# A change to a kernel

A Trainium2 kernel in raw Bass. Each change is traced through the code before it is run; then its result is given, and at the end why.

## The inputs

From the reference program:

~~~python
kernel_name = 'mk_adaln_d1_jaxref_r8_807a4a'
~~~

The reference program's inputs, by name, type and shape:

~~~text
L0_attn_x: float32 [16, 256, 128]
L0_attn_W_Q: float32 [128, 128]
L0_attn_W_K: float32 [128, 128]
L0_attn_W_V: float32 [128, 128]
L0_attn_W_O: float32 [128, 128]
L0_ffn_ln_w: float32 [128]
L0_ffn_Wg: float32 [128, 8]
L0_ffn_bg: float32 [8]
L0_ffn_W1a: float32 [8, 128, 512]
L0_ffn_b1a: float32 [8, 512]
L0_ffn_W1b: float32 [8, 128, 512]
L0_ffn_b1b: float32 [8, 512]
L0_ffn_W2: float32 [8, 512, 128]
L0_ffn_b2: float32 [8, 128]
L0_c: float32 [16, 128]
L0_wmod: float32 [128, 768]
~~~

## The kernel

This version passes the check below. Parts that the changes do not touch are left out, as marked.

~~~python
from contextlib import ExitStack
import numpy as np
import concourse.bass as bass
from concourse import mybir
F32 = mybir.dt.float32
F16 = mybir.dt.float16
BF16 = mybir.dt.bfloat16
I32 = mybir.dt.int32
U32 = mybir.dt.uint32
ALU = mybir.AluOpType
ACT = mybir.ActivationFunctionType
AX = mybir.AxisListType
P = 128
B, S, D = 16, 256, 128
H, DK = 16, 8
E, K, F = 8, 2, 512
NS = S // P
HG = 4
SLOT = P // HG
FB = F // P
TS = 256
# ... lines 22 to 26 left out
ROWW = D + 4
W_IDX, W_WGT = D, D + 1
NOUT = B * S * K
CHUNK = F // NS
# ... lines 31 to 34 left out
ROW = S // 4
NC = S // ROW
PAIRS = 2
BY_QUERY = [(0, 0, (0, 1, 2, 3)), (0, 1, (0, 1, 2, 3)), (1, 0, (0, 1, 2, 3)), (0, 2, (0, 1)), (0, 2, (2, 3)), (0, 3, (0, 1)),
            (0, 3, (2, 3)), (1, 1, (0, 1, 2, 3)), (1, 2, (0, 1)), (1, 2, (2, 3)), (1, 3, (0, 1)), (1, 3, (2, 3))]
LAST_QUERY = (6, 11)
NQ = len(BY_QUERY)
# ... lines 42 to 44 left out
AT_CHUNK = {(c, n): FIRST_COL[u] + at for u, unit in enumerate(BY_KEY) for c, n, at in unit}
C_COS, C_SIN, C_E, C_BASE, C_TOK, C_POW, C_EXP, C_J = 0, 8, 24, 32, 40, 44, 48, 50
# ... lines 47 to 49 left out
        self.sem, self.names = sem, names.split()
    def after(self, n, name):
        return times(n, len(self.names), self.names.index(name) + 1)
def times(n, k, c=0):
    if isinstance(n, int):
        return n * k + c
    m, r, unroll = n
    return m * (unroll * k) + (r * k + c)
def plus(n, by):
    if isinstance(n, int):
        return n + by
    m, r, unroll = n
    return m + (r + by) // unroll, (r + by) % unroll, unroll
def due(count):
    return not isinstance(count, int) or count > 0
def build(nc, x_in, wq, wk, wv, wo, ln_w, wg, bg, w1a, b1a, w1b, b1b, w2, b2, c_in, wmod, const32,
          const16, constb, dummy_in, out):
    ctx = ExitStack()
    with ctx:
# ... lines 69 to 72 left out
        def steps(name, names):
            return Steps(sem(name), names)
# ... lines 75 to 78 left out
        c16 = sb("c16", [P, 3, P], F16)
        cb = sb("cb", [P, 2 * ROW], BF16)
        ident32 = sb("ident32", [P, P])
        ident16, before16, ones16 = c16[:, 0, :], c16[:, 1, :], c16[:, 2, :]
# ... lines 83 to 104 left out
        mv = sb("mv", [P, 2, NS, 2])
        ve = sb("ve", [P, 2, NS])
        rstd = sb("rstd", [P, 2, NS])
        xhat0 = sb("xhat0", [P, NS, D])
# ... lines 109 to 141 left out
        den = sb("den", [P, NS])
        rank = sb("rank", [P, NS, E])
        filled = sb("filled", [P, E])
        at_e = sb("at_e", [P, NS, K, E])
        pos_f = sb("pos_f", [P, NS, K])
        pos_i = sb("pos_i", [P, 2, NS, K], I32)
        tok = c32[:, C_TOK:C_TOK + K * NS].rearrange("p (k s) -> p k s", s=NS)
        send = sb("send", [P, 2, K, NS, ROWW])
# ... lines 150 to 158 left out
        xt = sb("xt", [P, 2, 2, TS], F16)
        hh = sb("hh", [P, 2, FB, TS], F16)
        hl = sb("hl", [P, 2, FB, TS], F16)
        yb = sb("yb", [P, 2, NS, D])
# ... lines 163 to 174 left out
        banks = [ctx.enter_context(nc.psum_tensor(f"bank{i}", [P, 512], F32)) for i in range(8)]
        row_bank, col_bank = banks[0:2], banks[2:4]
        o_bank, chain_a, chain_b, tail_bank = banks[4:8]
        chain_b16 = chain_b[:].bitcast(F16)
# ... lines 179 to 194 left out
        vecn = steps("vecn", "stats0 stats1 aggr0 aggr1 xhat0 xhat1")
# ... lines 196 to 200 left out
        rows_ready, max_ready = sem("rows_ready"), sem("max_ready")
# ... lines 202 to 209 left out
        vec3b = steps("vec3b", "stats0 stats1 aggr0 aggr1 xhat0 xhat1 ms")
# ... lines 211 to 213 left out
        act3b = steps("act3b", "sq0 sq1")
        act_xn = steps("act_xn", "xn_t xn_hi")
        gap_exp = sem("gap_exp")
        act_place = steps("act_place", "copy")
# ... lines 218 to 224 stand in the diff
        padded = sem("padded")
        g_arrived = [sem(f"g_arrived{r}") for r in range(4)]
        named = steps("named", "number weight")
        pe_x = sem("pe_x")
        act_x = sem("act_x")
        pe_ab, act_silu, vec_h, act_hh, vec_hl = sem("pe_ab"), sem("act_silu"), sem("vec_h"), sem("act_hh"), sem("vec_hl")
        pe_y, vec_y, act_y = sem("pe_y"), sem("vec_y"), sem("act_y")
# ... lines 232 to 240 left out
        def norms_of(norm, routing):
            return slice(0 if norm else 1, 2 if routing else 1)
# ... lines 243 to 246 left out
        def experts_of(eng):
# ... lines 248 to 253 left out
            def read_next(j):
                m, r, _ = j
# ... lines 256 to 293 left out
        def _(sp):
# ... lines 295 to 311 left out
            def iteration(i, sending, placing, routing, closing, s2, s1, s0, norm):
# ... lines 313 to 321 left out
                if norm:
                    b = i + 3
                    par = b % 2
                    if due(b - 1):
                        sp.wait_ge(low_weights, b - 1)
                    sp.dma_start(wstage[:, par, 0, :], w1a_v[b // 2, par]).then_inc(wstage_in[par], 16)
                    sp.dma_start(wstage[:, par, 1, :], w1b_v[b // 2, par]).then_inc(wstage_in[par], 16)
                    sp.dma_start(wstage[:, par, 2, :].rearrange("p (c d) -> p c d", d=D), w2_v[b // 2, par]).then_inc(wstage_in[par], 16)
                if i == B - 1:
                    sp.wait_ge(early_table.sem, len(early_table.names))
                    sp.wait_ge(sent[0], 64 * ((EARLY_B + 1) // 2))
                    sp.wait_ge(sent[1], 64 * (EARLY_B // 2))
# ... lines 334 to 348 left out
            def load(j):
                r = j[1]
                if due(times(plus(j, -4), 1, 1)):
                    sp.wait_ge(pe_x, times(plus(j, -4), 1, 1))
# ... lines 353 to 364 left out
            def place_max(b, half):
                pair = pair_of(b, half)
                sp.wait_ge(max_turned, 2 * b + half + 1)
                for c in range(NC):
                    to = qk_t[2 * SLOT * pair + 3 * DK + c:2 * SLOT * pair + 2 * SLOT:SLOT, b % 3, 0:HG, :]
                    for n in range(2):
                        at = ROW * c + SLOT * n
# ... lines 372 to 384 left out
            def finish(n):
                m, r, _ = n
# ... lines 387 to 393 left out
        def _(pool):
# ... lines 395 to 406 left out
                pool.wait_ge(vec_place.sem, vec_place.after(b, "pos_i"))
# ... lines 408 to 411 left out
            def iteration(i, sending, placing, routing, closing, s2, s1, s0, norm):
                bn, b0, b1, bb, bs, bz = i + 3, i + 2, i + 1, i - 2, i - 3, i - 4
# ... lines 414 to 419 left out
                if s1:
                    at = slice(CHUNK * b1, CHUNK * b1 + CHUNK)
# ... lines 422 to 442 left out
                if routing:
                    par = bb % 2
# ... lines 445 to 469 left out
            def add_turned(b, s):
                pool.wait_ge(vec0.sem, vec0.after(b, f"sin{s}"))
                nc.gpsimd.tensor_tensor(turned[:, s], turn_c[:, s], turn_s[:, s], ALU.add).then_inc(pool0.sem, 1)
# ... lines 473 to 480 left out
            def name_rows(j):
                m, r, _ = j
# ... lines 483 to 486 left out
                nc.gpsimd.tensor_copy(number_of[:, r], g_in[:, r, :, W_IDX].bitcast(I32)).then_inc(named.sem, 1)
# ... lines 488 to 503 left out
            def finish(n):
                m, r, _ = n
                pool.wait_ge(y_back[r], times((m, 0, 1), 16, 16))
                if due(times(plus(n, -4), 1, 1)):
                    pool.wait_ge(vec_gate, times(plus(n, -4), 1, 1))
                nc.gpsimd.tensor_tensor(ysum[:, r], y_in[:, r, :, 0, :], y_in[:, r, :, 1, :], ALU.add).then_inc(pool_sum, 1)
            in_fours(pool, 0, B, finish)
        @block.scalar
        def _(act):
# ... lines 513 to 515 left out
            act.dma_start(c16[:], const16).then_inc(consts_in, 16)
# ... lines 517 to 521 left out
            nc.scalar.activation(w_t[:], banks[2][:].rearrange("p (n d) -> p n d", d=D), ACT.Copy).then_inc(setup_act.sem, 1)
            act.wait_ge(setup_vec.sem, 2)
            act.wait_ge(init_pool, 4)
            def iteration(i, sending, placing, routing, closing, s2, s1, s0, norm):
                b0, b1, ba, bb, bs = i + 2, i + 1, i - 1, i - 2, i - 3
# ... lines 527 to 529 left out
                if i == -1:
                    act.wait_ge(setup_pe.sem, 4)
                    nc.scalar.activation(b1_sb[:], o_bank[:, 0:2 * E * FB].rearrange("p (n c) -> p n c", n=2), ACT.Copy).then_inc(setup_act.sem, 1)
                for k in range(NK):
                    if i >= B:
                        tile_step(*tile_of(i, k))
                    if s2:
# ... lines 537 to 540 left out
                        nc.scalar.activation(probs[:, k // 3, first:end], col_bank[k % 2][:, 0:end - first], ACT.Exp, scale=SM_SCALE).then_inc(probs_ready, 1)
                    if closing:
                        if k == 5:
                            act.wait_ge(probs_used, HG * 2 * (ba + 1))
                            nc.scalar.activation(o_t[:, ba % 2], o_bank[:].rearrange("p (g t) -> p g t", t=S), ACT.Copy).then_inc(group_saved, 1)
                        if k == 11:
                            act.wait_ge(pe3a.sem, pe3a.after(ba, "on_t"))
                            nc.scalar.activation(on_sb[:], tail_bank[:, 0:S], ACT.Copy).then_inc(act3a.sem, 1)
                    if placing:
                        if k == 3:
                            act.wait_ge(pe3b.sem, pe3b.after(bs, "xn_t"))
                            nc.scalar.activation(xn_t[:], tail_bank[:, 0:S], ACT.Copy).then_inc(act_xn.sem, 1)
                            if due(64 * (bs // 2)):
                                act.wait_ge(sent[bs % 2], 64 * (bs // 2))
                            nc.scalar.activation(send[:, bs % 2, 0, :, 0:D].bitcast(F16)[:, :, 0:D], xn[:], ACT.Copy).then_inc(act_xn.sem, 1)
                        if k == 7:
                            act.wait_ge(low_xn, bs + 1)
                            nc.scalar.activation(send[:, bs % 2, 1, :, 0:D].bitcast(F16), send[:, bs % 2, 0, :, 0:D].bitcast(F16), ACT.Copy).then_inc(act_place.sem, 1)
                        if k == 9 and i < B:
                            act.wait_ge(vec3c.sem, vec3c.after(bs, "gap"))
# ... lines 561 to 565 left out
                    if s1 and k == 1:
# ... lines 567 to 569 left out
                        nc.scalar.activation(qk_t[:, b1 % 3, :, P:], chain_b16.rearrange("p (j t) -> p j t", t=P), ACT.Copy).then_inc(later_saved, 1)
                    if s0:
# ... lines 572 to 574 left out
                        if k == 8:
                            act.wait_ge(wstage_in[b0 % 2], 48 * (b0 // 2 + 1))
                            nc.scalar.activation(we_hi[:, :, CHUNK * b0:CHUNK * b0 + CHUNK], wstage[:, b0 % 2], ACT.Copy).then_inc(act0.sem, 1)
                        if k == 5:
                            act.wait_ge(v_ready, 2 * (b0 + 1))
                            if due(2 * HG * (b0 - 2)):
                                act.wait_ge(probs_used, 2 * HG * (b0 - 2))
                            for n in range(2):
                                rows_n = slice(ROW * n, ROW * n + ROW)
                                nc.scalar.activation(v_aug[rows_n, b0 % 3, :, :, :, 2 * DK * n:2 * DK * n + DK], tail_bank[rows_n, 0:S].rearrange("p (c j g w) -> p c j g w", j=HG, g=PAIRS, w=DK), ACT.Copy).then_inc(act0.sem, 1)
                        if k in (6, 7):
# ... lines 586 to 588 left out
                            nc.scalar.activation(slots[:, H:, 0:2, :], turned[:, t, H:].unsqueeze(2).broadcast_to([P, H, 2, DK]), ACT.Copy).then_inc(act0.sem, 1)
                        if k == 10:
                            act.wait_ge(pe0.sem, pe0.after(b0, "t0"))
                            if due(b0 - 2):
                                act.wait_ge(cols_ready, NK * (b0 - 2))
                            nc.scalar.activation(qk_t[:, b0 % 3, :, 0:P], chain_b16.rearrange("p (j t) -> p j t", t=P), ACT.Copy).then_inc(act0.sem, 1)
                if i == B - 1:
                    save_x(tile_number(0))
            def save_x(j):
# ... lines 598 to 604 stand in the diff
                    act.wait_ge(pe_y, times(plus(j, -2), 1, 1))
                nc.scalar.activation(hh[:, j[1] % 2, f], h32[:, f], ACT.Copy).then_inc(act_hh, 1)
            def weigh(j):
                r = j[1]
                if due(times((j[0], 0, 1), 32)):
                    act.wait_ge(y_sent[r], times((j[0], 0, 1), 32))
                act.wait_ge(vec_y, times(j, 1, 1))
                act.wait_ge(named.sem, named.after(j, "weight"))
                for s in range(NS):
                    nc.scalar.activation(y_sb[:, r, s], yb[:, r % 2, s], ACT.Copy, scale=weight_of[:, r, s:s + 1]).then_inc(act_y, 1)
            known_experts, read_next_experts, read_first_experts = experts_of(act)
            def tile_step(j, f, more=True):
                e = known_experts(j)[0]
                act.wait_ge(pe_ab, times(j, FB, f + 1))
                if due(times(plus(j, -1), FB, f + 1)):
                    act.wait_ge(vec_h, times(plus(j, -1), FB, f + 1))
                nc.scalar.activation(silu_a[:, f], banks[f][:, 0:TS], ACT.Silu, bias=b1_sb[:, 0, bass.ds(e * FB + f, 1)]).then_inc(act_silu, 1)
                if f == 1 and more:
                    save_x(plus(j, 1))
# ... lines 624 to 641 left out
            def store(n):
                m, r, _ = n
# ... lines 644 to 647 left out
        def _(vec):
# ... lines 649 to 656 left out
            def moments(b, vecs, st, mv):
                vec.wait_ge(vecs.sem, vecs.after(b, "stats1"))
                vec.nop(nofuse=True)
                for s in range(NS):
                    nc.vector.bn_aggr(mv[:, s], st[:, s]).then_inc(vecs.sem, 1)
            def variance(i, norm, routing):
                norms = norms_of(norm, routing)
                if norm:
                    vec.wait_ge(vecn.sem, vecn.after(i + 3, "aggr1"))
                if routing:
                    vec.wait_ge(vec3b.sem, vec3b.after(i - 2, "aggr1"))
                nc.vector.scalar_tensor_tensor(out=ve[:, norms], in0=mv[:, norms, :, 1], scalar=EPS_LN, in1=mv[:, norms, :, 1], op0=ALU.add, op1=ALU.max).then_inc(var_ready, 1)
            def normed(i, b, vecs, mv, rstd, xhat):
                vec.wait_ge(rstd_ready, i + 4)
                for s in range(NS):
                    nc.vector.tensor_scalar(xhat[:, s], x_sb[:, NS * b + s, :],
                                            mv[:, s, 0:1], rstd[:, s:s + 1], ALU.subtract, ALU.mult).then_inc(vecs.sem, 1)
# ... lines 674 to 690 left out
            def max_of(b, u):
                half, c, js = BY_QUERY[u]
                pair, seg = pair_of(b, half), ROW * (c + 1)
                vec.wait_ge(rows_ready, NQ * b + u + 1)
# ... lines 695 to 697 left out
                nc.vector.tensor_reduce(nmax[:, pair, js[0]:js[-1] + 1, 3 * DK + c], scores, AX.X, ALU.max, negate=True).then_inc(max_ready, 1)
            def turn_max(b, half):
                vec.wait_ge(max_ready, NQ * b + LAST_QUERY[half] + 1)
# ... lines 701 to 711 left out
            def gate_out(b):
                par = b % 2
                vec.wait_ge(pe_wo, b + 1)
                vec.wait_ge(mod_in[par], 16 * (b // 2 + 1))
                nc.vector.tensor_tensor(gated[:], tail_bank[:, 0:S].rearrange("p (s d) -> p s d", d=D),
                                        mod_b[:, par, 0:D].unsqueeze(1).broadcast_to([P, NS, D]), ALU.mult).then_inc(gated_ready, 1)
            def mean_square(b):
                vec.wait_ge(act3b.sem, act3b.after(b, "sq1"))
                nc.vector.tensor_scalar(ms[:], ssum[:], 1.0 / D, EPS_RMS, ALU.mult, ALU.add).then_inc(vec3b.sem, 1)
# ... lines 721 to 724 left out
            def route(b, part):
                if part == 0:
                    vec.wait_ge(pe3b.sem, pe3b.after(b, "logits"))
                    nc.vector.tensor_tensor(logits[:], chain_a[:, 0:NS * E].rearrange("p (s e) -> p s e", e=E),
                                            bg_sb[:].unsqueeze(1).broadcast_to([P, NS, E]), ALU.add).then_inc(logits_ready, 1)
# ... lines 730 to 738 left out
                if part == 2:
                    vec.wait_ge(vec3c.sem, vec3c.after(b, "idx1"))
                    nc.vector.tensor_tensor(chosen[:], c32[:, C_E:C_E + E].unsqueeze(1).unsqueeze(1).broadcast_to([P, NS, K, E]),
                                            top_i[:, :, 0:K].unsqueeze(3).broadcast_to([P, NS, K, E]), ALU.is_equal).then_inc(vec3c.sem, 1)
                    vec.wait_ge(vec3c.sem, vec3c.after(b, "chosen"))
                    nc.vector.tensor_tensor(member[:], chosen[:, :, 0], chosen[:, :, 1], ALU.add).then_inc(vec3c.sem, 1)
                    nc.vector.tensor_tensor(gap[:], top[:, :, 1], top[:, :, 0], ALU.subtract).then_inc(vec3c.sem, 1)
            def place(b):
                if b == EARLY_B:
                    vec.wait_ge(early_table.sem, early_table.after(0, "count"))
                vec.wait_ge(pe_rank.sem, pe_rank.after(b, "ranks"))
                nc.vector.tensor_tensor(rank[:], chain_a[:, 0:NS * E].rearrange("p (s e) -> p s e", e=E),
# ... lines 751 to 756 stand in the diff
                    vec.wait_ge(gap_exp, b + 1)
                    nc.vector.tensor_scalar(den[:], egap[:], 1.0, None, ALU.add).then_inc(vec_place.sem, 1)
# ... lines 759 to 771 stand in the diff
                bn, b0, b1, ba, bb, bs = i + 3, i + 2, i + 1, i - 1, i - 2, i - 3
                if i == -2:
                    set_up()
                if i == 0:
                    vec.wait_ge(moe_consts_in, 16 * N_MOE_CONST)
# ... lines 777 to 780 left out
                for k in range(NK):
# ... lines 782 to 787 left out
                    if norm:
                        if k == 2:
                            if bn == 0:
                                vec.wait_ge(x_in0, 16)
                            if bn == 2:
                                vec.wait_ge(x_in1, 16)
# ... lines 794 to 801 stand in the diff
                        if k == 3:
                            vec.wait_ge(pool3a.sem, pool3a.after(bb, "resid"))
                            statistics(bb, vec3b, st3)
                        if k == 4:
                            moments(bb, vec3b, st3, mv[:, 1])
                        if k == 6:
                            normed(i, bb, vec3b, mv[:, 1], rstd[:, 1], xhat3)
                        if k == 10:
                            mean_square(bb)
                    if (norm or routing) and k == 4:
                        variance(i, norm, routing)
                    if s0:
                        if k in (4, 5):
                            turn(b0, (4, 5).index(k))
                        if k in (6, 7):
# ... lines 817 to 822 stand in the diff
                        if k == 7:
                            route(bs, 0)
                            route(bs, 1)
                        if k == 8:
                            route(bs, 2)
                        if k == (10 if i < B else 11):
                            place(bs)
# ... lines 830 to 837 left out
            def set_up():
                vec.wait_ge(setup_pe.sem, 3)
                nc.vector.tensor_scalar(scale_in[:], banks[1][:, B:2 * B], 1.0, None, ALU.add).then_inc(setup_vec.sem, 1)
# ... lines 841 to 852 left out
                for n, g in ((0, 0), (1, 3)):
                    nc.vector.scalar_tensor_tensor(out=gate[:, g], in0=h_s[0:B, n, :], scalar=-1.0, in1=gated[0:B, n, :], op0=ALU.add, op1=ALU.mult).then_inc(setup_vec.sem, 1)
                nc.vector.tensor_scalar(gate[:, 2], gate[:, 2], 1.0, None, ALU.add).then_inc(setup_vec.sem, 1)
                vec.wait_ge(consts_in, 16 * N_CONST)
                nc.vector.tensor_copy(filled[:], c32[:, C_BASE:C_BASE + E]).then_inc(init_vec, 1)
# ... lines 858 to 860 left out
            def count_early():
                nc.vector.memset(tab[:], 0.0).then_inc(early_table.sem, 1)
                vec.wait_ge(early_table.sem, early_table.after(0, "clear"))
                vec.wait_ge(vec_place.sem, vec_place.after(EARLY_B - 1, "filled"))
                nc.vector.tensor_tensor(count[:, each], filled[:], base, ALU.subtract).then_inc(early_table.sem, 1)
            def full_tiles(steps):
# ... lines 867 to 869 left out
                nc.vector.tensor_scalar(tab_i[:, 1], tab_i[:, 1], TS.bit_length() - 1, None, ALU.logical_shift_right).then_inc(steps.sem, 1)
# ... lines 871 to 873 left out
            def passed(steps, first, end):
# ... lines 875 to 879 left out
                nc.vector.tensor_reduce(tj[:, 0, 0:n], cmp_j[:, 0:n], AX.X, ALU.add).then_inc(steps.sem, 1)
            def offsets(steps, first, end):
# ... lines 882 to 885 left out
                nc.vector.tensor_reduce(tj[:, 1, 0:n], cmp_j[:, 0:n], AX.X, ALU.add).then_inc(steps.sem, 1)
            def first_rows(steps, first, end):
                n = end - first
                vec.wait_ge(steps.sem, steps.after(0, "offset"))
                nc.vector.scalar_tensor_tensor(out=tj[:, 2, 0:n], in0=iota[:, 0:n], scalar=float(TS), in1=tj[:, 1, 0:n], op0=ALU.mult, op1=ALU.add).then_inc(steps.sem, 1)
                vec.wait_ge(steps.sem, steps.after(0, "row0"))
                nc.vector.tensor_scalar(tj[:, 3, 0:n], tj[:, 2, 0:n], -float(REGION), float(E * REGION), ALU.add, ALU.min).then_inc(steps.sem, 1)
                vec.wait_ge(steps.sem, steps.after(0, "row"))
                nc.vector.tensor_copy(tile_row[:, first:end], tj[:, 3, 0:n]).then_inc(steps.sem, 1)
            def experts(steps, first, end):
                n = end - first
                vec.wait_ge(steps.sem, steps.after(0, "row_i"))
                nc.vector.tensor_scalar(tj[:, 4, 0:n], tj[:, 0, 0:n], -1.0, float(E - 1), ALU.add, ALU.min).then_inc(steps.sem, 1)
                vec.wait_ge(steps.sem, steps.after(0, "expert"))
                nc.vector.tensor_copy(tile_e[:, first:end], tj[:, 4, 0:n]).then_inc(steps.sem, 1)
            def first_tiles():
# ... lines 902 to 905 left out
                nc.vector.tensor_scalar(weight[:, padded_each], tiles[:, padded_each], -float(TS), float(REGION), ALU.mult, ALU.add).then_inc(steps.sem, 1)
                nc.vector.tensor_tensor_scan(ends[:, padded_each], tiles[:, padded_each], zero[:, padded_each], 0.0, ALU.add, ALU.add).then_inc(steps.sem, 1)
# ... lines 908 to 911 left out
                nc.vector.scalar_tensor_tensor(out=left[:, each], in0=tiles[:, each], scalar=float(EARLY), in1=ends[:, each], op0=ALU.add, op1=ALU.subtract).then_inc(steps.sem, 1)
                vec.wait_ge(steps.sem, steps.after(0, "left"))
                nc.vector.scalar_tensor_tensor(out=done[:, each], in0=left[:, each], scalar=0.0, in1=tiles[:, each], op0=ALU.max, op1=ALU.min).then_inc(steps.sem, 1)
            def last_tiles(k):
                steps = last_table
                if k == 0:
                    vec.wait_ge(early_table.sem, len(early_table.names))
                    vec.wait_ge(vec_place.sem, vec_place.after(B - 1, "filled"))
                    nc.vector.tensor_copy(tab_i[:, 0], filled[:]).then_inc(steps.sem, 1)
                    nc.vector.scalar_tensor_tensor(out=count[:, each], in0=filled[:], scalar=float(TS - 1), in1=base, op0=ALU.add, op1=ALU.subtract).then_inc(steps.sem, 1)
# ... lines 922 to 927 left out
                if k == 3:
                    vec.wait_ge(steps.sem, steps.after(0, "left"))
                    nc.vector.tensor_tensor_scan(ends[:, padded_each], left[:, padded_each], zero[:, padded_each], 0.0, ALU.add, ALU.add).then_inc(steps.sem, 1)
# ... lines 931 to 933 left out
                if k == 4:
                    vec.wait_ge(steps.sem, steps.after(0, "net"))
                    nc.vector.tensor_scalar(weight[:, padded_each], net[:, padded_each], float(TS), float(REGION), ALU.mult, ALU.add).then_inc(steps.sem, 1)
# ... lines 937 to 948 left out
            def tile_step(j, f):
                e, _, before_last = known_experts(j)
                finished = due(times(plus(j, -1), 1))
                if f == 0 and finished:
                    bias_out(plus(j, -2), before_last)
                vec.wait_ge(act_silu, times(j, FB, f + 1))
                if due(times(plus(j, -1), FB, f + 1)):
                    vec.wait_ge(vec_hl, times(plus(j, -1), FB, f + 1))
                nc.vector.scalar_tensor_tensor(out=h32[:, f], in0=banks[f][:, TS:2 * TS], scalar=b1_sb[:, 1, bass.ds(e * FB + f, 1)],
                                               in1=silu_a[:, f], op0=ALU.add, op1=ALU.mult).then_inc(vec_h, 1)
# ... lines 959 to 964 left out
            def tile(j):
                e, last, _ = known_experts(j)
                for f in range(FB):
                    tile_step(j, f)
                return e, last
            def bias_out(j, e):
# ... lines 971 to 978 stand in the diff
                tile(tile_number(n))
            in_fours(vec, EARLY, NT - 1, tile)
            e, last = tile(tile_number(NT - 1))
            bias_out(tile_number(NT - 2), last)
            bias_out(tile_number(NT - 1), e)
            vec.wait_ge(gb_in, 16)
            def finish(n):
                m, r, _ = n
# ... lines 987 to 989 left out
                if due(times((m, 0, 1), 16)):
                    vec.wait_ge(out_done[r], times((m, 0, 1), 16))
                nc.vector.tensor_tensor(res[:, r], ygate[:, r], x_sb[:, bass.ds(times(n, NS), NS), :], ALU.add).then_inc(vec_res, 1)
            in_fours(vec, 0, B, finish)
        @block.tensor
        def _(pe):
            mm = nc.tensor.matmul
# ... lines 997 to 1002 left out
            pe.wait_ge(wmod_in_sem, 16)
            pe.wait_ge(setup_act.sem, 1)
            for n in range(2):
                mm(banks[1][:, B * n:B * n + B], wmod_sb[:, D * n:D * n + D], silu_c[:], start=(n == 0), stop=True, skip_group_check=True)
# ... lines 1007 to 1012 stand in the diff
                    t = nc.tensor.transpose(o_bank[:, E * FB * n:E * FB * (n + 1)], b1_rows[:, n, :], ident32[0:E * FB, 0:E * FB])
                t.then_inc(setup_pe.sem, 1)
            def project(b):
                for s in range(NS):
                    t = mm(chain_b[:, S * s:S * s + S], ht32[:, P * s:P * s + P], w_t[:, 0:2, :].rearrange("p n d -> p (n d)"), start=(s == 0), stop=True, skip_group_check=True)
                t.then_inc(pe0.sem, 1)
            def project_values(b):
                columns = w_t[:, 2].rearrange("p (j g n w) -> p j g n w", g=PAIRS, n=2, w=DK)
                for c in range(NC):
                    for n in range(2):
                        o = tail_bank[ROW * n:ROW * n + ROW, ROW * c:ROW * c + ROW].rearrange("p (j g w) -> p j g w", g=PAIRS, w=DK)
                        t = mm(o, ht32[:, ROW * c:ROW * c + ROW], columns[:, :, :, n, :], start=(c == 0), stop=True, skip_group_check=True)
                        if c == NC - 1:
                            t.then_inc(v_ready, 1)
            def turn_tile(b, s):
                tok_q = qk_tok[:, b % 2, s].rearrange("p (j g) w -> p j (g w)", g=HG)
                for j in range(2 * HG):
                    t = nc.tensor.transpose(chain_b16[:, P * j:P * j + P], tok_q[:, j, :], ident16)
                return t
            def scores_by_query(b, u):
# ... lines 1033 to 1038 left out
                if due(NQ * b + u - 1):
                    pe.wait_ge(max_ready, NQ * b + u - 1)
# ... lines 1041 to 1046 left out
            def mask_by_query(u):
                _, c, js = BY_QUERY[u]
                seg = ROW * (c + 1)
                last_keys = row_bank[u % 2][:, 0:seg * len(js)].rearrange("p (j t) -> p j t", t=seg)[:, :, seg - ROW:]
                mm(last_keys, ident16, mask_q.unsqueeze(1).broadcast_to([P, len(js), ROW]), start=False, stop=True, skip_group_check=True).then_inc(rows_ready, 1)
# ... lines 1052 to 1063 left out
            def mask_by_key(k):
# ... lines 1065 to 1072 left out
                mm(firsts, ident16, mask, start=False, stop=True, skip_group_check=True).then_inc(cols_ready, 1)
            def values(b, half, chunks):
# ... lines 1075 to 1078 left out
                for c in chunks:
                    for j in range(HG):
                        at = AT_CHUNK[c, j % 2]
# ... lines 1082 to 1085 left out
            def out_rows(b):
                pe.wait_ge(group_saved, b + 1)
                for s in range(NS):
                    for g in range(PAIRS):
                        at = P * (PAIRS * s + g)
                        t = nc.tensor.transpose(tail_bank[:, at:at + P], o_t[:, b % 2, g, P * s:P * s + P], ident32[:])
                t.then_inc(pe3a.sem, 1)
            def ranks(b):
# ... lines 1094 to 1098 left out
                mm(chain_a[:, 2 * E:3 * E], ones16, member[:, 1], start=False, stop=True, skip_group_check=True).then_inc(pe_rank.sem, 1)
            def iteration(i, sending, placing, routing, closing, s2, s1, s0, norm):
                b0, b1, ba, bb, bs = i + 2, i + 1, i - 1, i - 2, i - 3
# ... lines 1102 to 1108 left out
                for k in range(NK):
                    if i >= B:
                        if (i, k) == (B, 0):
                            pe.wait_ge(max_ready, NQ * B)
# ... lines 1113 to 1115 left out
                    if s1:
                        scores_by_query(b1, k)
                    if s2:
                        scores_by_key(i, k)
                    if s1:
# ... lines 1121 to 1126 stand in the diff
                            pe.wait_ge(act0.sem, act0.after(b0 - 1, "h32"))
                        if 0 <= bs - 1 < B:
                            pe.wait_ge(vec_place.sem, vec_place.after(bs - 1, "filled"))
                        for s in range(NS):
                            t = nc.tensor.transpose(chain_a[:, P * s:P * s + P], xhat0[:, s], ident32[:])
# ... lines 1132 to 1137 left out
                    if routing and k == 1:
                        pe.wait_ge(act3a.sem, act3a.after(bb, "on_sb"))
                        for s in range(NS):
                            at = slice(P * s, P * s + P)
                            t = mm(tail_bank[:, at], on_sb[:, at], w_t[:, 3], start=(s == 0), stop=True, skip_group_check=True)
                        t.then_inc(pe_wo, 1)
                    if closing and k == 2:
                        values(ba, 1, (0,))
                    if closing and k == 4:
                        values(ba, 1, (1, 2, 3))
# ... lines 1148 to 1153 stand in the diff
                        project(b0)
                    if placing and k == 3:
                        if routing:
                            pe.wait_ge(gated_ready, bb + 1)
                        pe.wait_ge(vec_xn.sem, vec_xn.after(bs, "xn1"))
                        for s in range(NS):
                            t = nc.tensor.transpose(tail_bank[:, P * s:P * s + P], xn[:, s], ident32[:])
                        t.then_inc(pe3b.sem, 1)
                    if s0 and k == 5:
                        if placing:
                            pe.wait_ge(act_xn.sem, act_xn.after(bs, "xn_t"))
# ... lines 1165 to 1170 stand in the diff
                            pe.wait_ge(act0.sem, act0.after(b0, "h32"))
                        for s in range(NS):
                            t = mm(chain_a[:, E * s:E * s + E], xn_t[:, P * s:P * s + P], wg_sb[:], start=(s == 0), stop=True, skip_group_check=True)
                        t.then_inc(pe3b.sem, 1)
# ... lines 1175 to 1182 left out
                    if placing and k == (10 if i < B else 11):
                        pe.wait_ge(logits_ready, bs + 1)
                        ranks(bs)
# ... lines 1186 to 1189 left out
                    if closing and k == 11:
                        pe.wait_ge(vec3a.sem, vec3a.after(ba, "on"))
                        for s in range(NS):
                            t = nc.tensor.transpose(tail_bank[:, P * s:P * s + P], o_n[:, s], ident32[:])
                        t.then_inc(pe3a.sem, 1)
                if i == B - 1:
                    pe.wait_ge(later_saved, B)
                    turn_rows(tile_number(0))
# ... lines 1198 to 1206 stand in the diff
                        t = nc.tensor.transpose(o[:, TS * h + P * s:TS * h + P * s + P], words[:, D * h:D * h + D], ident16)
                t.then_inc(pe_x, 1)
            known_experts, read_next_experts, read_first_experts = experts_of(pe)
            def tile_step(j, f, more=True):
                e, last, _ = known_experts(j)
                x_hi, x_lo = xt[:, j[1] % 2, 0, :], xt[:, j[1] % 2, 1, :]
                if f == 0:
                    pe.wait_ge(act_x, times(j, 1, 1))
                if due(times(plus(j, -1), FB, f + 1)):
                    pe.wait_ge(vec_h, times(plus(j, -1), FB, f + 1))
                at = bass.ds(e * F + f * P, P)
                for n in range(2):
                    o = banks[f][:, TS * n:TS * n + TS]
                    mm(o, we_hi[:, n, at], x_hi, start=(n == 0), stop=False, skip_group_check=True)
                    mm(o, we_hi[:, n, at], x_lo, start=False, stop=False, skip_group_check=True)
                    t = mm(o, we_lo[:, n, at], x_hi, start=False, stop=True, skip_group_check=True)
                t.then_inc(pe_ab, 1)
                if f == 1 and more:
                    turn_rows(plus(j, 1))
                if f == FB - 1:
                    if due(times(j, 1)):
                        project_out(plus(j, -1), last)
                    read_next_experts(j)
            def tile(j, more=True):
                e = known_experts(j)[0]
                for f in range(FB):
                    tile_step(j, f, more)
                return e
# ... lines 1235 to 1245 stand in the diff
                        o = y[:, D * s:D * s + D]
                        tok_s = slice(P * s, P * s + P)
                        mm(o, hh[:, par, f, tok_s], we_hi[:, 2, at], start=(s == 0 and f == 0), stop=False, skip_group_check=True)
                        mm(o, hh[:, par, f, tok_s], we_lo[:, 2, at], start=False, stop=False, skip_group_check=True)
                        t = mm(o, hl[:, par, f, tok_s], we_hi[:, 2, at], start=False, stop=(f == FB - 1), skip_group_check=True)
# ... lines 1251 to 1256 left out
def constants():
# ... lines 1258 to 1274 left out
    c16 = np.stack([np.eye(P), p[:, None] < p[None, :], np.ones((P, P))], 1).astype(np.float16)
# ... lines 1276 to 1283 left out
def kernel(**inputs):
# ... lines 1285 to 1289 left out
    c, c16, masks, dummy = constants()
# ... lines 1291 to 1300 left out
~~~

## The check

Each version is built for the chip and then run in the instruction-level simulator with its race detector on. The run must end, and the outputs must be finite and agree with the reference within bounds. A version can fail by a data race, a semaphore race, a deadlock, NaN or inf, wrong values, a read of memory that it has not written, or a refusal by the build. The simulator fills memory that was never written with NaN and refuses most reads of bytes that still belong to an earlier tile.

## Change 1, to the kernel above

~~~diff
--- before.py
+++ after.py
@@ -218,7 +218,7 @@
         pool3b = steps("pool3b", "scaled shifted rms")
         low_xn = sem("low_xn")
         pe_rank = steps("pe_rank", "ranks")
-        vec_place = steps("vec_place", "rank filled den at w1 pos_f tok w2 pos_i")
+        vec_place = steps("vec_place", "tok rank filled den at w1 pos_f w2 pos_i")
         sent = [sem("sent0"), sem("sent1")]
         early_table = steps("early_table", "clear count count_i tiles_i tiles weight sum cmp e part offset row0 row row_i expert expert_i left done")
         last_table = steps("last_table", "ends count count_i tiles_i tiles left sum next net weight cmp e part offset row0 row row_i expert expert_i")
@@ -598,7 +598,7 @@
                 act.wait_ge(pe_x, times(j, 1, 1))
                 if due(times(plus(j, -2), FB, FB)):
                     act.wait_ge(pe_ab, times(plus(j, -2), FB, FB))
-                nc.scalar.activation(xt[:, j[1] % 2], chain_b16[:, 0:2 * TS].rearrange("p (h t) -> p h t", t=TS), ACT.Copy).then_inc(act_x, 1)
+                nc.scalar.activation(xt[:, j[1] % 2], chain_b16[:, 2 * TS * (j[1] % 2):2 * TS * (j[1] % 2) + 2 * TS].rearrange("p (h t) -> p h t", t=TS), ACT.Copy).then_inc(act_x, 1)
             def high(j, f):
                 act.wait_ge(vec_h, times(j, FB, f + 1))
                 if due(times(plus(j, -2), 1, 1)):
@@ -751,6 +751,11 @@
                                         filled[:].unsqueeze(1).broadcast_to([P, NS, E]), ALU.add).then_inc(vec_place.sem, 1)
                 vec.wait_ge(vec_place.sem, vec_place.after(b, "rank"))
                 nc.vector.tensor_tensor(filled[:], filled[:], chain_a[:, NS * E:(NS + 1) * E], ALU.add).then_inc(vec_place.sem, 1)
+            def number_rows(b):
+                if due(b // 2):
+                    vec.wait_ge(sent[b % 2], 64 * (b // 2))
+                nc.vector.scalar_tensor_tensor(out=send[:, b % 2, :, :, W_IDX].bitcast(I32), in0=tok, scalar=float(NS * K * b), in1=tok,
+                                               op0=ALU.add, op1=ALU.max).then_inc(vec_place.sem, 1)
             def place_rows(b, k):
                 to_send = send[:, b % 2]
                 if k == 0:
@@ -759,13 +764,10 @@
                     nc.vector.tensor_tensor(at_e[:], chosen[:], rank[:].unsqueeze(2).broadcast_to([P, NS, K, E]), ALU.mult).then_inc(vec_place.sem, 1)
                 if k == 1:
                     vec.wait_ge(vec_place.sem, vec_place.after(b, "at"))
-                    if due(b // 2):
-                        vec.wait_ge(sent[b % 2], 64 * (b // 2))
                     nc.vector.reciprocal(to_send[:, 0, :, W_WGT], den[:]).then_inc(vec_place.sem, 1)
                     nc.vector.tensor_reduce(pos_f[:], at_e[:], AX.X, ALU.add).then_inc(vec_place.sem, 1)
-                    nc.vector.scalar_tensor_tensor(out=to_send[:, :, :, W_IDX].bitcast(I32), in0=tok, scalar=float(NS * K * b), in1=tok, op0=ALU.add, op1=ALU.max).then_inc(vec_place.sem, 1)
                 if k == 2:
-                    vec.wait_ge(vec_place.sem, vec_place.after(b, "tok"))
+                    vec.wait_ge(vec_place.sem, vec_place.after(b, "pos_f"))
                     nc.vector.tensor_tensor(to_send[:, 1, :, W_WGT], to_send[:, 0, :, W_WGT], egap[:], ALU.mult).then_inc(vec_place.sem, 1)
                     nc.vector.tensor_copy(pos_i[:, b % 2], pos_f[:]).then_inc(vec_place.sem, 1)
             def iteration(i, sending, placing, routing, closing, s2, s1, s0, norm):
@@ -794,8 +796,6 @@
                             statistics(bn, vecn, st0)
                         if k == 3:
                             moments(bn, vecn, st0, mv[:, 0])
-                        if k == 8:
-                            normed(i, bn, vecn, mv[:, 0], rstd[:, 0], xhat0)
                     if routing:
                         if k == 1:
                             gate_out(bb)
@@ -817,6 +817,10 @@
                             high_queries(b0, (6, 7).index(k))
                     if closing and k == 9:
                         divide(ba)
+                    if norm and k == 9:
+                        normed(i, bn, vecn, mv[:, 0], rstd[:, 0], xhat0)
+                    if placing and k == 9:
+                        number_rows(bs)
                     if placing:
                         if k == 0:
                             scale_norm(bs)
@@ -971,8 +975,8 @@
                 vec.wait_ge(pe_y, times(j, 1, 1))
                 if due(times(plus(j, -2), NS, NS)):
                     vec.wait_ge(act_y, times(plus(j, -2), NS, NS))
-                y = o_bank
-                nc.vector.tensor_tensor(yb[:, j[1] % 2], y[:, 0:NS * D].rearrange("p (s d) -> p s d", d=D),
+                y = o_bank[:, NS * D * (j[1] % 2):NS * D * (j[1] % 2) + NS * D]
+                nc.vector.tensor_tensor(yb[:, j[1] % 2], y.rearrange("p (s d) -> p s d", d=D),
                                         b2_sb[:, bass.ds(e, 1), :].broadcast_to([P, NS, D]), ALU.add).then_inc(vec_y, 1)
             pipeline(iteration)
             for n in range(3 * FB, EARLY):
@@ -1007,6 +1011,9 @@
             mm(banks[3][0:B, :], silu_c[:], wmod_sb[:, 2 * D:6 * D], start=True, stop=True).then_inc(setup_pe.sem, 1)
             pe.wait_ge(consts_in, 16 * N_CONST)
             pe.wait_ge(init_vec, 2)
+            def warm(bank, n):
+                for _ in range(n):
+                    mm(bank[:, 0:3 * P], ident16, c16[:].rearrange("p n d -> p (n d)"), start=True, stop=True, skip_group_check=True)
             def turn_biases():
                 pe.wait_ge(b1_in_sem, 32)
                 for n in range(2):
@@ -1121,6 +1128,14 @@
                         mask_by_query(k)
                     if s2:
                         mask_by_key(k)
+                    if i == -1:
+                        warm(col_bank[0], 2)
+                    if i == B - 1:
+                        if k == 0:
+                            pe.wait_ge(max_ready, NQ * B)
+                        warm(row_bank[0], 3)
+                    if i == -2 and k == 0:
+                        warm(tail_bank, 3)
                     if s0 and k == 0:
                         pe.wait_ge(vecn.sem, vecn.after(b0, "xhat1"))
                         if due(b0):
@@ -1148,6 +1163,7 @@
                     if s0 and k == 3:
                         if i == -2:
                             pe.wait_ge(setup_act.sem, 2)
+                            warm(col_bank[0], 3)
                         pe.wait_ge(act0.sem, act0.after(b0, "h32"))
                         if due(b0):
                             pe.wait_ge(later_saved, b0)
@@ -1165,6 +1181,8 @@
                         elif routing:
                             pe.wait_ge(gated_ready, bb + 1)
                         project_values(b0)
+                        if i == -2:
+                            warm(col_bank[0], 12)
                     if placing and k == 6:
                         pe.wait_ge(act_xn.sem, act_xn.after(bs, "xn_t"))
                         if s0:
@@ -1198,9 +1216,9 @@
             def turn_rows(j):
                 r = j[1]
                 pe.wait_ge(g_arrived[r], times((j[0], 0, 1), 16, 16))
-                if due(times(plus(j, -1), 1, 1)):
-                    pe.wait_ge(act_x, times(plus(j, -1), 1, 1))
-                o = chain_b16
+                if due(times(plus(j, -2), 1, 1)):
+                    pe.wait_ge(act_x, times(plus(j, -2), 1, 1))
+                o = chain_b16[:, 2 * TS * (r % 2):2 * TS * (r % 2) + 2 * TS]
                 for h in range(2):
                     for s in range(NS):
                         words = g_in[:, r, s, 0:D].bitcast(F16)
@@ -1235,11 +1253,11 @@
             def project_out(j, e):
                 par = j[1] % 2
                 pe.wait_ge(vec_hl, times(j, FB, FB))
-                if due(times(plus(j, -1), 1, 1)):
-                    pe.wait_ge(vec_y, times(plus(j, -1), 1, 1))
+                if due(times(plus(j, -2), 1, 1)):
+                    pe.wait_ge(vec_y, times(plus(j, -2), 1, 1))
                 if is_tile(j, 0):
                     pe.wait_ge(group_saved, B)
-                y = o_bank
+                y = o_bank[:, NS * D * par:NS * D * par + NS * D]
                 for f in range(FB):
                     at = bass.ds(e * F + f * P, P)
                     for s in range(NS):
~~~

### Trace

1. Hunks in order.
- `vec_place`: `tok` moves from sixth name to first; nine names before and after.
- `save_x`: reads half `j[1] % 2` of `chain_b16` (512 fp16 columns) instead of always the first half.
- New `number_rows(b)`: writes `send[..., W_IDX]`, takes over the `sent` wait and increments `tok`.
- `place_rows`: loses that wait and that write; k == 2 waits on `pos_f`.
- `normed` for `xhat0` moves from k == 8 to k == 9, followed by `number_rows(bs)`.
- `bias_out`: reads half `j[1] % 2` of `o_bank` (256 fp32 columns).
- `warm`: dummy matmuls into `col_bank[0]`, `row_bank[0]` and `tail_bank`.
- `turn_rows`: writes a half of `chain_b16`; its `act_x` wait goes from tile j-1 to j-2.
- `project_out`: writes a half of `o_bank`; its `vec_y` wait goes from j-1 to j-2.

2. `vec_place` order. For batch b, `number_rows(bs)` runs at k == 9 and `place(bs)` at k == 10 (11 in the tail), giving tok, rank, filled. `place_rows` then gives den, at (k 0), w1, pos_f (k 1), w2, pos_i (k 2). That matches the new list. The call site of `place_rows` is left out. It needs three parts after `place`, which sits at slot 10 or 11, so the parts appear to fall in the next iteration; if they keep early slots, they precede the next `number_rows`. For b = 0, "filled" is 3; for b = 1 it is 12; for b = 15 it is 138. Readers use `after` and shift with the names.

3. Does `reciprocal` into `send` lose its guard? `number_rows(b)` waits `sent[b % 2]` at 64*(b//2) earlier on the same vector stream: none for b = 0, 64 for b = 2, 448 for b = 15. The w1 write follows that wait. At k == 2, `pos_f` has the index after `w1`, so w2's read of w1 is covered. Pool waits on `pos_i`, the last name, so `tok` is landed before sending. This closes on `pool.wait_ge(vec_place.sem, vec_place.after(b, "pos_i"))`. Operands and shapes of the moved instruction are unchanged.

4. Does the later `normed` block anything? Its consumer is the PE transpose in the next iteration, `pe.wait_ge(vecn.sem, vecn.after(b0, "xhat1"))` at k == 0. The xhat0 and xhat1 names stay after aggr1. No printed PE wait in slots 8 to 11 needs it.

5. Warm matmuls. Operands are `ident16` [128,128] and 384 fp16 columns of `c16`, into 384 fp32 columns of one bank; `pe.wait_ge(consts_in, 16 * N_CONST)` precedes them. `banks[2]` held the setup data read into `w_t`. The PE waits `setup_act.sem` at 1 before using `silu_c`, so the `w_t` copy appears to be increment 2, and the first warm there follows `setup_act.sem >= 2`. At i == -1, `s2` is off, so `col_bank[0]` has no printed reader.
At i == 15, `b1` = 16 and no query scores are made. The wait `max_ready >= NQ * B` (192) covers the last read of `row_bank[0]`; every score it counts was issued by iteration 14. `tail_bank` at i == -2 comes before `project_values(0)`; setup use of that bank, if any, is in left-out lines.

6. `chain_b`: can PE write one half while ScalarE reads the other? Both halves are one 2 KiB bank, and the Trainium skill on PSUM states that two engines in one bank and quadrant collide even on disjoint columns. `turn_rows(j+1)` is called in `tile_step(j, 1)`. Before that, `tile_step(j, 0)` executed `pe.wait_ge(act_x, times(j, 1, 1))`, so the read for tile j has completed. For j = 0, act_x >= 1 is met before tile 1's transposes; for j = 5, act_x >= 6. The weakened wait was therefore redundant, and the bank is still used in turn. Parities agree because r is taken modulo 4. Closed by the f == 0 wait.

7. `o_bank`: the same question. `project_out(j)` writes columns 256*par to 256*par+255; `bias_out(j-1)` reads the other 256 columns of the same bank, on all 128 partitions. The old wait, `vec_y >= times(plus(j, -1), 1, 1)`, put the read before the write. The new one only covers `bias_out(j-2)`. Something else must order them.
The PE's other waits include `vec_hl >= times(j, FB, FB)` in `project_out(j)` and `act_x`, `vec_h` in `tile_step(j+1, ...)`; `g_arrived` in `turn_rows(j+2)` waits for a load and does not order them. On the vector queue `bias_out(j-1)` stands at f == 0 of tile j+1. So `vec_h` of tile j gives nothing, and the question is where `vec_hl` for (j, 3) is produced.

8. The `hl` lines are left out, but the printed end fixes their place. Vector runs `tile(NT - 1)`, then `bias_out(NT - 2)`, then `bias_out(NT - 1)`, which waits `pe_y >= NT`. That needs `project_out(NT - 1)`, which needs all `vec_hl` of tile NT-1. No flush stands between, so `hl(NT-1, 3)` is within the tile itself. Nothing printed makes the last tile differ, so `hl(j, 3)` precedes `bias_out(j-1)`.

9. A middle trip, j = 5. Vector: `hl(5,3)` raises `vec_hl` to 24; next, at tile 6 f == 0, `bias_out(4)` waits `pe_y >= 5` and reads `o_bank[:, 0:256]`, then raises `vec_y` to 5. PE: after `project_out(4)` (pe_y = 5) it runs tile 6's matmuls, which need `vec_h` up to 24, then `project_out(5)` waits `vec_hl >= 24` and `vec_y >= 4`. `vec_y` is 4 after `bias_out(3)`. So the PE may write `o_bank[:, 256:512]` while vector reads columns 0 to 255. No edge runs from `bias_out(4)` to that matmul.
At the first trips: `project_out(0)` has no reader before it; `project_out(1)` has no `vec_y` wait at all and can meet `bias_out(0)`. At the end, `project_out(NT - 1)` is released by `hl(NT-1, 3)`, and the vector instruction right after that is `bias_out(NT - 2)`: both start together.

10. Data in the other half is not the trouble. `start` on s == 0, f == 0 clears written bits over the bank, not data, and the other half's accumulation is already complete (`pe_y`). Column sharing of `yb` is still guarded by `act_y`. So the fault is the bank access, not the values.

11. Ranking. The `o_bank` overlap is the one fault found: TensorE write against VectorE read, same bank, all quadrants, unordered from tile 1 on and released by nearly the same event. The Trainium skill says the hardware neither stalls nor arbitrates there. The forecast is a race report for a PSUM bank conflict. The residual doubt is whether the detector treats disjoint columns of one bank as a conflict.

Verdict before the run: it fails with a data race (chance of passing: 24 in 100).

### Result

The version failed with a data race.

~~~text
PsumBankConflict: PSUM bank conflict (core 0): DVE READ(bank4) and the earlier PE WRITE(bank4) both use PSUM bank 4, partitions 0-31, and nothing orders them: the earlier instruction is PE instruction #3836 and engine DVE is only synchronized with PE instructions through #3792.
Prior Instruction I-16294 :  PE Matmult out=[dt.float32@bank4_set+384:[[512, 128], [1, 128]]] in=[dt.float16@we_hi_set:R[PE_tmp_16285][[12288, 128], [1, 128]], dt.float16@hl_set+1408:[[2048, 128], [1, 128]]] start_tensor_calc=False stop_tensor_calc=False tile_size=(128, 128) tile_position=(0, 0) 
Current Instruction I-8257 : DVE TensorTensor out=[dt.float32@yb_set:[[512, 128], [1, 256]]] in=[dt.float32@bank4_set:[[512, 128], [1, 256]], dt.float32@b2_sb_set:R[DVE_tmp_8262][[1024, 128], [0, 2], [1, 128]]] op=AluOpType.add  update:S[vec_y]++1
~~~

## Trying a fix

Step 9 found it: the PE write at `bank4_set+384`, reading `hl_set+1408`, is an odd tile's `project_out`; the DVE read of columns 0 to 255 is the preceding tile's `bias_out`. The repair must order that read first, so `project_out` waits for `vec_y` of tile j-1.

~~~diff
--- before.py
+++ after.py
@@ -1254,6 +1254,6 @@
                 par = j[1] % 2
                 pe.wait_ge(vec_hl, times(j, FB, FB))
-                if due(times(plus(j, -2), 1, 1)):
-                    pe.wait_ge(vec_y, times(plus(j, -2), 1, 1))
+                if due(times(plus(j, -1), 1, 1)):
+                    pe.wait_ge(vec_y, times(plus(j, -1), 1, 1))
                 if is_tile(j, 0):
                     pe.wait_ge(group_saved, B)
~~~

`project_out(j)` now starts after `bias_out(j-1)` raised `vec_y` to j, and `bias_out(j)` still waits for `pe_y`, so bank 4 is used in turn. No cycle arises: `bias_out(j-1)` needs only `project_out(j-1)` and older `act_y` counts. The `chain_b` halves are ordered by the `act_x` wait at f == 0. A later fault hidden so far, in the last tiles or in left-out lines, is the small remaining risk. Chance of passing: 91 in 100.

The patched version passed the check.

The run confirms that the restored wait orders `bias_out(j-1)` before `project_out(j)`; the patched version was not run on a chip. This cures the fault and gives up the overlap of those two, so the `o_bank` halves stay but separate nothing. Keeping the overlap would need another bank. "needs only `project_out(j-1)` and older `act_y` counts" is incomplete: `bias_out(j-1)` also queues behind the vector work of tile j. No hunk is proven alone.

## Why change 1 failed

The deciding rule comes from the message and the Trainium skill on PSUM: two engines conflict by bank and quadrant, disjoint columns included. Before the change, `pe.wait_ge(vec_y, times(plus(j, -1), 1, 1))` made the read precede the next projection.

A chip could be harmed where the two accesses overlap in time: that page gives error 1004 and mostly wrong data for colliding reads.

The trace in hindsight. The forecast before the run was right, for the real cause. Steps 7 to 9 decided it, and the counts in step 9 recount correctly.

Step 1 is false in "from sixth name": `tok` was the seventh of nine. Nothing later used that number; 3, 12 and 138 in step 2 stand. Step 9 is too broad in "`project_out(0)` has no reader before it": no `bias_out` precedes it, but ScalarE reads `o_bank` into `o_t`, and `pe.wait_ge(group_saved, B)` orders that read.

Step 6 holds: `tile_step(j, 0)` waits for `act_x` >= j+1 before `turn_rows(j+1)`, so the `chain_b` hunks did not cause this. The patched version keeps them and passes.

Steps 2, 5 and 8 rested partly on left-out lines: the `place_rows` call site, the setup increments and the place of `vec_hl`. The result settles step 11's doubt: the checker counts disjoint columns of one bank as a conflict. The patched version also retains the warm matmuls and `number_rows`.

To carry over. When a PSUM buffer is split into halves of one bank and a wait is relaxed by one turn, check that another wait still orders the two engines on the whole bank and quadrant; disjoint columns do not separate them.
